# A change to a kernel

A Trainium2 kernel in Tile. Each change is traced through the code before it is run; then its result is given, and at the end why.

## The inputs

From the reference program:

~~~python
kernel_name = 'mk_perceiver_d1_seqx_r2_31ae89'
~~~

The reference program's inputs, by name, type and shape:

~~~text
x: float32 [16, 128, 512]
ctx_1024: float32 [16, 2048, 512]
L0_attn_Wq_down: float32 [512, 1024]
L0_attn_Wk_down: float32 [512, 1024]
L0_attn_Wv_down: float32 [512, 1024]
L0_attn_Wq_up_c: float32 [64, 16]
L0_attn_Wq_up_e: float32 [64, 16]
L0_attn_Wk_up_c: float32 [64, 16]
L0_attn_Wk_up_e: float32 [64, 16]
L0_attn_Wv_up: float32 [64, 32]
L0_attn_Wc: float32 [512, 512]
L0_ffn_Wr: float32 [8, 512]
L0_ffn_A: float32 [8, 64, 512]
L0_ffn_Bw: float32 [8, 512, 64]
~~~

## The kernel

This version passes the check below.

~~~python
import math
from contextlib import ExitStack
import numpy as np
import concourse.bass as bass
import concourse.tile as tile
from concourse import bacc, mybir
from concourse._compat import with_exitstack
from concourse.bass_utils import run_bass_kernel_spmd
F32 = mybir.dt.float32
F32R = mybir.dt.float32r
AF = mybir.ActivationFunctionType
ALU = mybir.AluOpType
AX = mybir.AxisListType
PSUM = bass.MemoryType.PSUM
DRAM = bass.MemoryType.DRAM
P = 128
B, S, V, D = 16, 128, 2048, 512
H, L, DH = 16, 64, 32
DE = DH // 2
E, R = 8, 64
KC = D // P
VC = V // 512
HC = H // 4
GB = 4
EPS = 1e-5
SCALE = 1.0 / math.sqrt(DH)
NEG = -1e30
C_ID, C_MASK, C_COS, C_SIN, C_RANK = 0, 128, 256, 272, 288
C_N = 296
POOL_T = (3, 7)
POOL_N = (3, 7)
AHEAD = 2
def constants():
    c = np.zeros((P, C_N), np.float32)
    c[:, C_ID : C_ID + P] = np.eye(P)
    c[:, C_MASK : C_MASK + P] = np.where(np.tril(np.ones((S, S), bool)), 0.0, NEG)
    inv = (1.0 / np.float32(10000.0) ** (np.arange(0, DE, 2, dtype=np.float32) / DE)).astype(np.float32)
    freqs = np.arange(S, dtype=np.float32)[:, None] * inv[None, :]
    emb = np.concatenate((freqs, freqs), axis=-1)
    c[:, C_COS : C_COS + DE] = np.cos(emb)
    c[:, C_SIN : C_SIN + DE] = np.sin(emb) * np.tile(np.array([-1.0, 1.0], np.float32), DE // 2)
    c[:, C_RANK : C_RANK + E] = np.arange(E, 0, -1)
    return c
class Split:
    def __init__(self, hi, lo):
        self.hi, self.lo = hi, lo
    def __getitem__(self, at):
        return Split(self.hi[at], self.lo[at])
    def flat(self, pattern):
        return Split(self.hi.rearrange(pattern), self.lo.rearrange(pattern))
@with_exitstack
def perceiver_block(ctx: ExitStack, tc: tile.TileContext, io: dict, out: bass.AP):
    nc = tc.nc
    const = ctx.enter_context(tc.tile_pool(name="const", bufs=1))
    sb = ctx.enter_context(tc.tile_pool(name="sb", bufs=1))
    ps = ctx.enter_context(tc.tile_pool(name="ps", bufs=1, space=PSUM))
    dram = ctx.enter_context(tc.tile_pool(name="dram", bufs=1, space=DRAM))
    BUFS = {
        "stage": 4, "ctx_hi": 5, "ctx_lo": 5, "sc": 2,
        "pT_hi": 2, "pT_lo": 2, "x": 2, "h": 1, "h1": 1, "hT_hi": 1, "hT_lo": 1, "hT1_hi": 1, "hT1_lo": 1, "x1": 3, "f2k": 2, "vv": 2,
        "qk": 1, "qT_hi": 1, "qT_lo": 1, "att": 3, "aT": 2,
    }
    def new(tag, shape, name, dt=F32):
        return sb.tile(shape, dt, tag=tag, name=name, bufs=BUFS.get(tag, 2))
    PBUFS = {
        "sc": 2, "trB": 1, "av": 1, "tr": 2, "acc": 2}
    def bank(tag, name):
        return ps.tile([P, 512], F32, tag=tag, name=name, bufs=PBUFS[tag])
    def new_split(tag, shape, name):
        return Split(
            new(f"{tag}_hi", shape, f"{name}_hi", F32R), new(f"{tag}_lo", shape, f"{name}_lo", F32R)
        )
    def split(dst, src, low=None):
        nc.scalar.copy(dst.hi, src)
        (low or nc.vector).tensor_tensor(dst.lo, src, dst.hi.bitcast(F32), ALU.subtract)
    def product(acc, a, b, start, stop):
        nc.tensor.matmul(acc, a.hi, b.hi, start=start, stop=False)
        nc.tensor.matmul(acc, a.hi, b.lo, start=False, stop=False)
        nc.tensor.matmul(acc, a.lo, b.hi, start=False, stop=stop)
    cst = const.tile([P, C_N], F32, name="cst")
    nc.sync.dma_start(cst, io["consts"])
    ident = cst[:, C_ID : C_ID + P]
    mask = cst[:, C_MASK : C_MASK + S]
    mhalf = const.tile([P, 1], F32, name="mhalf")
    nc.gpsimd.memset(mhalf, -0.5)
    kb = Split(
        const.tile([P, HC, 4, S], F32R, name="kb_hi"), const.tile([P, HC, 4, S], F32R, name="kb_lo")
    )
    nc.gpsimd.memset(kb.hi.bitcast(F32), 0.0)
    nc.gpsimd.memset(kb.lo.bitcast(F32), 0.0)
    spill = dram.tile([B, S, D], F32, name="spill")
    rest_of = dram.tile([B, S, D], F32, name="rest_of")
    w_r = const.tile([P, KC, E], F32, name="w_r")
    nc.gpsimd.dma_start(w_r, io["WrT"].rearrange("(c p) n -> p c n", p=P))
    def small(n, tag, name, parts=P):
        return new(tag, [parts, n], name)
    def layernorm(src, name, tag="h"):
        stats = small(6, "stats", f"st_{name}")
        nc.vector.bn_stats(stats, src)
        mv = small(2, "mv", f"mv_{name}")
        nc.vector.bn_aggr(mv, stats)
        rstd = small(1, "rstd", f"rs_{name}")
        nc.gpsimd.tensor_scalar_add(rstd, mv[:, 1:2], EPS)
        nc.gpsimd.tensor_tensor(rstd, rstd, mhalf, ALU.pow)
        h = new(tag, [P, D], f"h_{name}")
        nc.vector.tensor_scalar(h, src, mv[:, 0:1], rstd, ALU.subtract, ALU.mult)
        return h
    def turned(src, name, at=0, tag="tr"):
        tr = bank(tag, f"tr_{name}")
        for c in range(4):
            nc.tensor.transpose(
                tr[:, c * P : (c + 1) * P], src[:, at + c * P : at + (c + 1) * P], ident
            )
        return tr
    def blocks(tr):
        return tr.rearrange("p (c t) -> p c t", c=4)
    w = {}
    def load_weights():
        for n in "qkvc":
            w[n] = Split(
                const.tile([P, KC, D], F32R, name=f"w_{n}_hi", tag=f"w_{n}_hi", bufs=1),
                const.tile([P, KC, D], F32R, name=f"w_{n}_lo", tag=f"w_{n}_lo", bufs=1),
            ) if n != "c" else None
        ups = {}
        for n in "qkv":
            up = ups[n] = const.tile([P, 2 * DH], F32, name=f"up_{n}")
            nc.gpsimd.memset(up, 0.0)
            for j in range(2):
                rows, at = slice(j * L, (j + 1) * L), j * DH
                if n == "v":
                    nc.gpsimd.dma_start(up[rows, at : at + DH], io["Wv_up"])
                else:
                    nc.gpsimd.dma_start(up[rows, at : at + DE], io[f"W{n}_up_c"])
                    nc.gpsimd.dma_start(up[rows, at + DE : at + DH], io[f"W{n}_up_e"])
        for n in "qkv":
            down = []
            for g, part in enumerate(("hi", "lo")):
                t = const.tile([P, 4, D], F32, tag=f"w_c_{part}", name=f"down_{n}_{g}", bufs=1)
                nc.sync.dma_start(
                    t, io[f"W{n}_downT"][g * 512 : (g + 1) * 512].rearrange("(a p) c -> p a c", p=P)
                )
                down.append(t)
            yield
            for c in range(KC):
                fold = bank("acc", f"fold_{n}_{c}")
                for pair in range(H // 2):
                    nc.tensor.matmul(
                        fold[:, pair * 2 * DH : (pair + 1) * 2 * DH],
                        down[pair // 4][:, pair % 4, c * P : (c + 1) * P],
                        ups[n],
                        start=True,
                        stop=True,
                    )
                split(w[n][:, c, :], fold)
                yield
        w["c"] = Split(
            const.tile([P, KC, D], F32R, name="w_c_hi", tag="w_c_hi", bufs=1),
            const.tile([P, KC, D], F32R, name="w_c_lo", tag="w_c_lo", bufs=1),
        )
        for i in range(2):
            t = new("stage", [P, 2, D], f"wc_{i}")
            nc.sync.dma_start(t, io["Wc"].rearrange("(c p) n -> p c n", p=P)[:, 2 * i : 2 * i + 2])
            split(w["c"][:, 2 * i : 2 * i + 2, :], t)
        yield
    class Stream:
        def __init__(self, tag, source, pool_parts):
            self.tag, self.source, self.pool_parts = tag, source, pool_parts
            self.ready, self.n = {}, 0
        def get(self, k):
            while self.n < min(k + 1 + AHEAD, 2 * VC * B):
                i = self.n
                t = new("stage", [P, 2, 512], f"{self.tag}_st_{i}")
                nc.sync.dma_start(t, self.source(*divmod(i, 2 * VC)))
                s = new_split("ctx", [P, 2, 512], f"{self.tag}_{i}")
                split(s, t, nc.gpsimd if i % (2 * VC) in self.pool_parts else None)
                self.ready[i] = s
                self.n += 1
            return self.ready.pop(k)
    def source_T(b, i):
        v, half = divmod(i, 2)
        return io["ctxT"][b, half * 256 : (half + 1) * 256, v * 512 : (v + 1) * 512].rearrange(
            "(c p) n -> p c n", p=P
        )
    def source_N(b, i):
        return io["ctx"][b, i * 256 : (i + 1) * 256].rearrange("(j p) d -> p j d", p=P)
    stream_T = Stream("ctxT", source_T, POOL_T)
    stream_N = Stream("ctx", source_N, POOL_N)
    state, tokens, heads = {}, {}, {}
    def scores(b):
        x = new("x", [P, D], f"x_{b}")
        nc.sync.dma_start(x, io["x"][b])
        h = layernorm(x, f"1_{b}", "h1")
        yield
        hT = new_split("hT1", [P, KC, S], f"hT1_{b}")
        split(hT, blocks(turned(h, f"1_{b}", 0, "trB")))
        yield
        sc = []
        mx = small(VC, "mx", f"mx_{b}")
        for v in range(VC):
            acc = bank("sc", f"psc_{b}_{v}")
            if v % 2 == 0:
                sc.append(new("sc", [P, 1024], f"sc_{b}_{v}"))
            for half in range(2):
                ct = stream_T.get((b * VC + v) * 2 + half)
                for j in range(2):
                    c = 2 * half + j
                    product(acc, hT[:, c, :], ct[:, j, :], c == 0, c == KC - 1)
                if half == 1:
                    nc.vector.tensor_scalar(
                        sc[-1][:, v % 2 * 512 : (v % 2 + 1) * 512], acc, 1.0, None, ALU.mult, ALU.max,
                        accum_out=mx[:, v : v + 1],
                    )
                yield
        nm = small(1, "nm", f"nm_{b}")
        nc.vector.tensor_reduce(nm, mx, AX.X, ALU.max, negate=True)
        parts = small(2, "parts", f"parts_{b}")
        for i in range(2):
            nc.scalar.activation(sc[i], sc[i], AF.Exp, bias=nm, accum_out=parts[:, i : i + 1])
        den = small(1, "den", f"den_{b}")
        nc.gpsimd.tensor_tensor(den, parts[:, :1], parts[:, 1:], ALU.add)
        rden = small(1, "rden", f"rden_{b}")
        nc.vector.reciprocal(rden, den)
        state[b] = (sc, rden)
        yield
    def gather(b):
        sc, rden = state.pop(b)
        def turn(v):
            pT = new_split("pT", [P, 4, P], f"pT_{b}_{v}")
            split(pT, blocks(turned(sc[v // 2], f"p_{b}_{v}", v % 2 * 512, "trB")))
            return pT
        acc = bank("av", f"av_{b}")
        ahead = turn(0)
        yield
        for v in range(VC):
            now = ahead
            if v == VC - 1:
                x = new("x", [P, D], f"xx_{b}")
                nc.sync.dma_start(x, io["x"][b])
            for half in range(2):
                ct = stream_N.get((b * VC + v) * 2 + half)
                for j in range(2):
                    n = 2 * half + j
                    product(
                        acc, now[:, n, :], ct[:, j, :],
                        v == 0 and n == 0, v == VC - 1 and n == 3,
                    )
                if half == 0 and v + 1 < VC:
                    ahead = turn(v + 1)
                yield
        x1 = new("x1", [P, D], f"x1_{b}")
        nc.vector.scalar_tensor_tensor(x1, acc, rden, x, ALU.mult, ALU.add)
        tokens[b] = x1
        yield
    def project(b):
        x1 = tokens.pop(b)
        h = layernorm(x1, f"2_{b}")
        hT = new_split("hT", [P, KC, S], f"hT2_{b}")
        yield
        split(hT, blocks(turned(h, f"2_{b}")))
        yield
        qk = new("qk", [P, 2, D], f"qk_{b}")
        vv = new("vv", [P, D], f"vv_{b}")
        for i, n in enumerate("qkv"):
            acc = bank("acc", f"{n}_{b}")
            for c in range(KC):
                product(acc, hT[:, c, :], w[n][:, c, :], c == 0, c == KC - 1)
                if c == 1:
                    yield
            nc.scalar.copy(vv if n == "v" else qk[:, i, :], acc)
            if n == "k":
                e = qk.rearrange("p i (h f) -> p (i h) f", f=DH)[:, :, DE:]
                rot = new("f2k", [P, 2 * H, DE], f"rot_{b}")
                for odd in range(2):
                    nc.gpsimd.tensor_tensor(
                        rot[:, :, odd::2],
                        e[:, :, 1 - odd :: 2],
                        cst[:, None, C_SIN + odd : C_SIN + DE : 2].to_broadcast([P, 2 * H, DE // 2]),
                        ALU.mult,
                    )
                nc.vector.tensor_tensor(
                    e, e, cst[:, None, C_COS : C_COS + DE].to_broadcast([P, 2 * H, DE]), ALU.mult
                )
                nc.vector.tensor_tensor(e, e, rot, ALU.add)
            yield
        qT = new_split("qT", [P, HC, S], f"qT_{b}")
        split(qT, blocks(turned(qk[:, 0, :], f"q_{b}")))
        kT = blocks(turned(qk[:, 1, :], f"k_{b}"))
        for j in range(4):
            rows = slice(j * DH, (j + 1) * DH)
            split(kb[rows, :, j, :], kT[rows])
        heads[b] = (x1, qT, vv)
        yield
    def attend(b):
        x1, qT, vv = heads.pop(b)
        nmx = small(H, "nmx", f"nmx_{b}")
        sm = small(H, "sm", f"sm_{b}")
        rsm = small(H, "rsm", f"rsm_{b}")
        atts = []
        for c in range(HC):
            acc = bank("acc", f"pss_{b}_{c}")
            product(acc, qT[:, c, :], kb[:, c].flat("p h t -> p (h t)"), True, True)
            att = new("att", [P, 4, S], f"att_{b}_{c}")
            hs = slice(4 * c, 4 * c + 4)
            for i in range(4):
                nc.vector.tensor_tensor_reduce(
                    att[:, i, :], acc[:, i * S : (i + 1) * S], mask, 1.0, -3e38, ALU.add, ALU.max,
                    accum_out=nmx[:, 4 * c + i : 4 * c + i + 1],
                )
            nc.vector.tensor_scalar_mul(nmx[:, hs], nmx[:, hs], -SCALE)
            for i in range(4):
                at = 4 * c + i
                nc.scalar.activation(
                    att[:, i, :], att[:, i, :], AF.Exp,
                    bias=nmx[:, at : at + 1], scale=SCALE, accum_out=sm[:, at : at + 1],
                )
            nc.vector.reciprocal(rsm[:, hs], sm[:, hs])
            nc.gpsimd.tensor_tensor(
                att, att, rsm[:, hs, None].to_broadcast([P, 4, S]), ALU.mult
            )
            atts.append(att)
            yield
        acc = bank("acc", f"y_{b}")
        for c in range(HC):
            aT = new("aT", [P, 4, S], f"aT_{b}_{c}")
            nc.scalar.copy(
                aT, blocks(turned(atts[c].rearrange("p h t -> p (h t)"), f"a_{b}_{c}"))
            )
            for j in range(4):
                at = c * P + j * DH
                nc.tensor.matmul(
                    acc[j * DH : (j + 1) * DH, c * P : (c + 1) * P],
                    vv[:, at : at + DH], aT[:, j, :], start=True, stop=True,
                )
            yield
        yT = new_split("hT", [P, HC, S], f"yT_{b}")
        split(yT, blocks(acc))
        acc = bank("acc", f"o_{b}")
        yield
        for c in range(HC):
            product(acc, yT[:, c, :], w["c"][:, c, :], c == 0, c == HC - 1)
        x2 = new("f2k", [P, D], f"x2_{b}")
        nc.vector.tensor_tensor(x2, acc, x1, ALU.add)
        nc.gpsimd.dma_start(spill[b], x2)
        yield
    def load_experts():
        for n, key in (("a", "AT"), ("b", "BT")):
            w[n] = []
            for i in range(2):
                t = new("stage", [P, 2, D], f"w{n}_{i}")
                nc.sync.dma_start(t, io[key].rearrange("(c p) n -> p c n", p=P)[:, 2 * i : 2 * i + 2])
                s = new_split("ctx", [P, 2, D], f"w_{n}_{i}")
                split(s, t)
                w[n].append(s)
        yield
    def prepare(b0):
        shape = [P, KC, GB, S]
        n = "kq"[b0 // GB % 2]
        hT = Split(
            const.tile(shape, F32R, tag=f"w_{n}_hi", name=f"hT3_hi_{b0}", bufs=1),
            const.tile(shape, F32R, tag=f"w_{n}_lo", name=f"hT3_lo_{b0}", bufs=1),
        )
        first = small(KC * GB, "first", f"first_{b0}")
        for g in range(GB):
            x2 = new("x", [P, D], f"x3_{b0}_{g}")
            nc.sync.dma_start(x2, spill[b0 + g])
            h = layernorm(x2, f"3_{b0}_{g}", "h1")
            r = new("hT1_hi", [P, D], f"res_{b0}_{g}")
            nc.gpsimd.tensor_tensor(r, x2, h, ALU.add)
            nc.sync.dma_start(rest_of[b0 + g], r)
            split(hT[:, :, g, :], blocks(turned(h, f"3_{b0}_{g}", 0, "trB")))
            yield
        first = first.rearrange("p (c g) -> p c g", c=KC)
        nc.gpsimd.tensor_tensor(
            first, hT.hi[:, :, :, 0].bitcast(F32), hT.lo[:, :, :, 0].bitcast(F32), ALU.add
        )
        lg = bank("av", f"lg_{b0}")
        for c in range(KC):
            nc.tensor.matmul(
                lg[:GB, :E], first[:, c, :], w_r[:, c, :], start=(c == 0), stop=(c == KC - 1)
            )
        def tiny(n, tag):
            return sb.tile([GB, n], F32, tag=f"g_{tag}", name=f"g_{tag}_{b0}", bufs=1)
        rank = cst[:GB, C_RANK : C_RANK + E]
        z = tiny(E, "z")
        nc.vector.tensor_copy(z, lg[:GB, :E])
        top, best = [], []
        for n in range(2):
            m, key, k, one = tiny(1, f"m{n}"), tiny(E, f"key{n}"), tiny(1, f"k{n}"), tiny(E, f"one{n}")
            nc.vector.tensor_reduce(m, z, AX.X, ALU.max)
            nc.vector.scalar_tensor_tensor(key, z, m, rank, ALU.is_equal, ALU.mult)
            nc.vector.tensor_reduce(k, key, AX.X, ALU.max)
            nc.vector.tensor_scalar(one, rank, k, None, ALU.is_equal)
            top.append(m)
            best.append(one)
            if n == 0:
                rest = tiny(E, "rest")
                nc.vector.scalar_tensor_tensor(rest, one, -3e38, z, ALU.mult, ALU.add)
                z = rest
        nm, ex, dn = tiny(1, "nm"), tiny(1, "ex"), tiny(1, "dn")
        nc.vector.tensor_scalar_mul(nm, top[0], -1.0)
        nc.scalar.activation(ex, top[1], AF.Exp, bias=nm)
        nc.vector.tensor_scalar_add(dn, ex, 1.0)
        nc.vector.reciprocal(dn, dn)
        gate = tiny(E, "gate")
        nc.vector.scalar_tensor_tensor(gate, best[1], ex, best[0], ALU.mult, ALU.add)
        wide = new("hT1_lo", [GB, E, R], f"wide_{b0}")
        nc.vector.tensor_scalar(wide, gate[:, :, None].to_broadcast([GB, E, R]), dn, None, ALU.mult)
        yield
        gp = bank("av", f"gp_{b0}")
        for m in range(KC):
            nc.tensor.matmul(
                gp[:, m * GB : (m + 1) * GB],
                wide.rearrange("b e r -> b (e r)")[:, m * P : (m + 1) * P],
                ident[:GB, :GB],
                start=True,
                stop=True,
            )
        gT = small(KC * GB, "gT", f"gT_{b0}")
        nc.vector.tensor_copy(gT, gp[:, : KC * GB])
        group[b0] = (hT, gT)
        yield
    def experts(b0):
        hT, gT = group.pop(b0)
        mid = []
        for m in range(KC):
            if m % 2 == 0:
                pair = Split(
                    new("stage", [P, 2, GB, S], f"mid_hi_{b0}_{m}", F32R),
                    new("stage", [P, 2, GB, S], f"mid_lo_{b0}_{m}", F32R),
                )
            acc = bank("sc", f"mid_{b0}_{m}")
            for c in range(KC):
                product(
                    acc,
                    w["a"][c // 2][:, c % 2, m * P : (m + 1) * P],
                    hT[:, c].flat("p g t -> p (g t)"),
                    c == 0,
                    c == KC - 1,
                )
            gated = new("pT_lo", [P, GB, S], f"gated_{b0}_{m}")
            nc.vector.tensor_tensor(
                gated,
                acc.rearrange("p (g t) -> p g t", g=GB),
                gT[:, m * GB : (m + 1) * GB, None].to_broadcast([P, GB, S]),
                ALU.mult,
            )
            split(pair[:, m % 2], gated)
            mid.append(pair[:, m % 2])
            yield
        for g in range(GB):
            acc = bank("sc", f"ffn_{b0}_{g}")
            for m in range(KC):
                product(acc, mid[m][:, g, :], w["b"][m // 2][:, m % 2, :], m == 0, m == KC - 1)
            res = new("pT_hi", [P, D], f"back_{b0}_{g}")
            nc.sync.dma_start(res, rest_of[b0 + g])
            o = new("vv", [P, D], f"out_{b0}_{g}")
            nc.vector.tensor_tensor(o, acc, res, ALU.add)
            nc.gpsimd.dma_start(out[b0 + g], o)
            yield
    def run(jobs):
        steps = []
        for n, (g, count, start, end) in enumerate(jobs):
            steps += [(start + (k + 0.5) / count * (end - start), n, g) for k in range(count)]
            steps.append((end, n, g))
        for _, _, g in sorted(steps, key=lambda s: s[:2]):
            next(g, None)
        for g, *_ in jobs:
            for _ in g:
                raise AssertionError("a job has more steps than it said")
    group = {}
    folding = load_weights()
    jobs = [(folding, 16, 0.0, 1.6)]
    for b in range(B):
        jobs += [
            (scores(b), 11, b - 0.25, b + 1.0),
            (gather(b), 10, b + 1.1, b + 2.15),
            (project(b), 9, b + 2.25, b + 3.0),
            (attend(b), 10, b + 3.1, b + 4.0),
        ]
    t = B + 1.2
    jobs.append((load_experts(), 1, t, t))
    for n in range(B // GB):
        jobs.append((prepare(n * GB), 7, t, t + 0.4))
        t = max(t + 0.4, B + 1.5)
        jobs.append((experts(n * GB), 9, t, t + 0.5))
        t += 0.1 if n + 2 < B // GB else 1.0
    run(jobs)
def kernel(**inputs):
    def laid(a):
        return np.ascontiguousarray(a)
    p = {k.removeprefix("L0_attn_").removeprefix("L0_ffn_"): np.asarray(v) for k, v in inputs.items()}
    arrays = {
        "x": laid(p["x"]),
        "ctx": laid(p["ctx_1024"]),
        "ctxT": laid(p["ctx_1024"].transpose(0, 2, 1)),
        "Wq_downT": laid(p["Wq_down"].T),
        "Wk_downT": laid(p["Wk_down"].T),
        "Wv_downT": laid(p["Wv_down"].T),
        "Wq_up_c": laid(p["Wq_up_c"]),
        "Wq_up_e": laid(p["Wq_up_e"]),
        "Wk_up_c": laid(p["Wk_up_c"]),
        "Wk_up_e": laid(p["Wk_up_e"]),
        "Wv_up": laid(p["Wv_up"]),
        "Wc": laid(p["Wc"]),
        "WrT": laid(p["Wr"].T),
        "AT": laid(p["A"].reshape(E * R, D).T),
        "BT": laid(p["Bw"].transpose(0, 2, 1).reshape(E * R, D)),
        "consts": constants(),
    }
    nc = bacc.Bacc("TRN2", target_bir_lowering=False, num_devices=1)
    io = {
        n: nc.dram_tensor(f"in_{n}_dram", a.shape, F32, kind="ExternalInput").ap()
        for n, a in arrays.items()
    }
    out = nc.dram_tensor("out_0_dram", (B, S, D), F32, kind="ExternalOutput").ap()
    with tile.TileContext(nc, schedule_with_timeline_sim=True) as tc:
        perceiver_block(tc, io, out)
    r = run_bass_kernel_spmd(nc, [{f"in_{n}_dram": a for n, a in arrays.items()}], core_ids=[0])
    return r.results[0]["out_0_dram"]
~~~

## The check

Each version is built for the chip and then run in the instruction-level simulator with its race detector on. The run must end, and the outputs must be finite and agree with the reference within bounds. A version can fail by a data race, a semaphore race, a deadlock, NaN or inf, wrong values, a read of memory that it has not written, or a refusal by the build. The simulator fills memory that was never written with NaN and refuses most reads of bytes that still belong to an earlier tile. Tile gives a tile its slot at its first write; tiles of one tag take their slots in the order in which the code first writes them, while other ready work may be reordered; a deadlock over slots is found when the kernel is built. The race detector takes semaphore waits and drains, with what follows from them, as order. Queue order serves between TensorE's matmuls and transposes, except in the row-tile case below; on another engine it does not order a compute instruction's write after an earlier compute instruction's read, whatever the distance. It also counts as data races, when nothing orders them, two engines on one PSUM bank and 32-partition quadrant, reads included; two matmuls from different row tiles of one tiling mode into one bank and quadrant; and two Pool instructions in which different Q7 cores both read or both write the same 16 partitions, the cores being counted from each operand's start partition. A wait on an engine's compute instruction covers its earlier compute instructions. Most reads of SBUF or PSUM bytes last written under another tensor's name are refused, padding included.

## Change 1, to the kernel above

~~~diff
--- before.py
+++ after.py
@@ -56,6 +56,7 @@
     ps = ctx.enter_context(tc.tile_pool(name="ps", bufs=1, space=PSUM))
     dram = ctx.enter_context(tc.tile_pool(name="dram", bufs=1, space=DRAM))
     BUFS = {
+        "yT_hi": 1, "yT_lo": 1,
         "stage": 4, "ctx_hi": 5, "ctx_lo": 5, "sc": 2,
         "pT_hi": 2, "pT_lo": 2, "x": 2, "h": 1, "h1": 1, "hT_hi": 1, "hT_lo": 1, "hT1_hi": 1, "hT1_lo": 1, "x1": 3, "f2k": 2, "vv": 2,
         "qk": 1, "qT_hi": 1, "qT_lo": 1, "att": 3, "aT": 2,
@@ -63,6 +64,7 @@
     def new(tag, shape, name, dt=F32):
         return sb.tile(shape, dt, tag=tag, name=name, bufs=BUFS.get(tag, 2))
     PBUFS = {
+        "yT_hi": 1, "yT_lo": 1,
         "sc": 2, "trB": 1, "av": 1, "tr": 2, "acc": 2}
     def bank(tag, name):
         return ps.tile([P, 512], F32, tag=tag, name=name, bufs=PBUFS[tag])
@@ -86,12 +88,9 @@
     kb = Split(
         const.tile([P, HC, 4, S], F32R, name="kb_hi"), const.tile([P, HC, 4, S], F32R, name="kb_lo")
     )
-    nc.gpsimd.memset(kb.hi.bitcast(F32), 0.0)
-    nc.gpsimd.memset(kb.lo.bitcast(F32), 0.0)
     spill = dram.tile([B, S, D], F32, name="spill")
     rest_of = dram.tile([B, S, D], F32, name="rest_of")
     w_r = const.tile([P, KC, E], F32, name="w_r")
-    nc.gpsimd.dma_start(w_r, io["WrT"].rearrange("(c p) n -> p c n", p=P))
     def small(n, tag, name, parts=P):
         return new(tag, [parts, n], name)
     def layernorm(src, name, tag="h"):
@@ -116,6 +115,8 @@
         return tr.rearrange("p (c t) -> p c t", c=4)
     w = {}
     def load_weights():
+        nc.gpsimd.memset(kb.hi.bitcast(F32), 0.0)
+        nc.gpsimd.memset(kb.lo.bitcast(F32), 0.0)
         for n in "qkvc":
             w[n] = Split(
                 const.tile([P, KC, D], F32R, name=f"w_{n}_hi", tag=f"w_{n}_hi", bufs=1),
@@ -128,10 +129,10 @@
             for j in range(2):
                 rows, at = slice(j * L, (j + 1) * L), j * DH
                 if n == "v":
-                    nc.gpsimd.dma_start(up[rows, at : at + DH], io["Wv_up"])
+                    nc.sync.dma_start(up[rows, at : at + DH], io["Wv_up"])
                 else:
-                    nc.gpsimd.dma_start(up[rows, at : at + DE], io[f"W{n}_up_c"])
-                    nc.gpsimd.dma_start(up[rows, at + DE : at + DH], io[f"W{n}_up_e"])
+                    nc.sync.dma_start(up[rows, at : at + DE], io[f"W{n}_up_c"])
+                    nc.sync.dma_start(up[rows, at + DE : at + DH], io[f"W{n}_up_e"])
         for n in "qkv":
             down = []
             for g, part in enumerate(("hi", "lo")):
@@ -332,7 +333,7 @@
                     vv[:, at : at + DH], aT[:, j, :], start=True, stop=True,
                 )
             yield
-        yT = new_split("hT", [P, HC, S], f"yT_{b}")
+        yT = new_split("yT", [P, HC, S], f"yT_{b}")
         split(yT, blocks(acc))
         acc = bank("acc", f"o_{b}")
         yield
@@ -343,6 +344,7 @@
         nc.gpsimd.dma_start(spill[b], x2)
         yield
     def load_experts():
+        nc.sync.dma_start(w_r, io["WrT"].rearrange("(c p) n -> p c n", p=P))
         for n, key in (("a", "AT"), ("b", "BT")):
             w[n] = []
             for i in range(2):
@@ -353,12 +355,18 @@
                 w[n].append(s)
         yield
     def prepare(b0):
-        shape = [P, KC, GB, S]
-        n = "kq"[b0 // GB % 2]
-        hT = Split(
-            const.tile(shape, F32R, tag=f"w_{n}_hi", name=f"hT3_hi_{b0}", bufs=1),
-            const.tile(shape, F32R, tag=f"w_{n}_lo", name=f"hT3_lo_{b0}", bufs=1),
-        )
+        shape = [P, 2, GB, S]
+        hT = []
+        for i in range(2):
+            if b0 // GB % 2:
+                hi, lo = (
+                    const.tile(shape, F32R, tag=f"w_{'qk'[i]}_{n}", name=f"hT3_{n}_{b0}_{i}", bufs=1)
+                    for n in ("hi", "lo")
+                )
+            else:
+                hi = new("sc", shape, f"hT3_hi_{b0}_{i}", F32R)
+                lo = new(("sc", "ctx_lo")[i], shape, f"hT3_lo_{b0}_{i}", F32R)
+            hT.append(Split(hi, lo))
         first = small(KC * GB, "first", f"first_{b0}")
         for g in range(GB):
             x2 = new("x", [P, D], f"x3_{b0}_{g}")
@@ -367,12 +375,18 @@
             r = new("hT1_hi", [P, D], f"res_{b0}_{g}")
             nc.gpsimd.tensor_tensor(r, x2, h, ALU.add)
             nc.sync.dma_start(rest_of[b0 + g], r)
-            split(hT[:, :, g, :], blocks(turned(h, f"3_{b0}_{g}", 0, "trB")))
+            tr = blocks(turned(h, f"3_{b0}_{g}", 0, "trB"))
+            for i in range(2):
+                split(hT[i][:, :, g, :], tr[:, 2 * i : 2 * i + 2])
             yield
         first = first.rearrange("p (c g) -> p c g", c=KC)
-        nc.gpsimd.tensor_tensor(
-            first, hT.hi[:, :, :, 0].bitcast(F32), hT.lo[:, :, :, 0].bitcast(F32), ALU.add
-        )
+        for i in range(2):
+            nc.gpsimd.tensor_tensor(
+                first[:, 2 * i : 2 * i + 2],
+                hT[i].hi[:, :, :, 0].bitcast(F32),
+                hT[i].lo[:, :, :, 0].bitcast(F32),
+                ALU.add,
+            )
         lg = bank("av", f"lg_{b0}")
         for c in range(KC):
             nc.tensor.matmul(
@@ -433,7 +447,7 @@
                 product(
                     acc,
                     w["a"][c // 2][:, c % 2, m * P : (m + 1) * P],
-                    hT[:, c].flat("p g t -> p (g t)"),
+                    hT[c // 2][:, c % 2].flat("p g t -> p (g t)"),
                     c == 0,
                     c == KC - 1,
                 )
@@ -469,21 +483,26 @@
                 raise AssertionError("a job has more steps than it said")
     group = {}
     folding = load_weights()
-    jobs = [(folding, 16, 0.0, 1.6)]
+    jobs = [(folding, 16, -0.1, 0.9)]
+    first = [
+        ((-0.6, 0.5), (0.5, 1.1), (1.1, 1.6), (1.6, 2.2)),
+        ((0.6, 1.5), (1.5, 2.2), (2.25, 2.9), (2.9, 3.6)),
+        ((1.4, 2.4), (2.5, 3.4), (3.5, 4.2), (4.25, 5.0)),
+    ]
     for b in range(B):
-        jobs += [
-            (scores(b), 11, b - 0.25, b + 1.0),
-            (gather(b), 10, b + 1.1, b + 2.15),
-            (project(b), 9, b + 2.25, b + 3.0),
-            (attend(b), 10, b + 3.1, b + 4.0),
-        ]
-    t = B + 1.2
-    jobs.append((load_experts(), 1, t, t))
-    for n in range(B // GB):
-        jobs.append((prepare(n * GB), 7, t, t + 0.4))
-        t = max(t + 0.4, B + 1.5)
-        jobs.append((experts(n * GB), 9, t, t + 0.5))
-        t += 0.1 if n + 2 < B // GB else 1.0
+        o = b - 0.6
+        times = ((o - 0.25, o + 1.0), (o + 1.1, o + 2.15), (o + 2.25, o + 3.0), (o + 3.1, o + 4.0))
+        if b < len(first):
+            times = first[b]
+        for job, count, when in zip((scores, gather, project, attend), (11, 10, 9, 10), times):
+            jobs.append((job(b), count, *when))
+    t = B - 0.6
+    jobs.append((load_experts(), 1, t + 0.9, t + 0.9))
+    for n, (p0, p1, e0, e1) in enumerate(
+        ((1.16, 1.4, 1.4, 1.9), (1.5, 1.9, 1.9, 2.4), (2.0, 2.4, 2.4, 2.9), (3.05, 3.3, 3.3, 3.9))
+    ):
+        jobs.append((prepare(n * GB), 7, t + p0, t + p1))
+        jobs.append((experts(n * GB), 9, t + e0, t + e1))
     run(jobs)
 def kernel(**inputs):
     def laid(a):
~~~

### Trace

1. The diff, in order.
 - `BUFS`: adds tags yT_hi and yT_lo, one slot each. `"sc": 2` is unchanged.
 - `PBUFS`: adds two keys that no `bank` call uses.
 - The kb memsets move into `load_weights`; the `w_r` DMA moves into `load_experts` and onto sync.
 - The `up` DMAs move from gpsimd to sync.
 - `attend`: yT takes its own tags instead of hT.
 - `prepare`: hT becomes two Splits of `[P, 2, GB, S]`, on tags sc and ctx_lo for even groups and w_q/w_k for odd groups. The splits into it, the `first` adds and the `experts` read follow the new indices.
 - The job times change for all jobs.

2. The moved kb memsets. `nc.gpsimd.memset(kb.hi.bitcast(F32), 0.0)` now runs at the first step of `folding`, at -0.1 + 0.5/16, about -0.07. The first access to kb is in project(0), which starts at 1.1, so the memset is traced first and the dependency is recorded. The off-diagonal zeros are therefore in place before `attend` reads them. This closes.

3. The moved DMAs. Each `up` tile gets `nc.gpsimd.memset(up, 0.0)` before its sync DMAs, and Tile orders a write after a write across queues. These are plain copies with no cast, so the Trainium skill's DMA page allows them from SP. `w_r` is written in `load_experts` at 15.4 + 0.9 = 16.3 and first read by the `lg` matmul in prepare(0), which starts at 16.56. Both close.

4. Are the weights written before project(0)? The folding job has 16 steps from -0.1 to 0.9, and project(0) starts at 1.1. `w["c"]` is replaced in the same job before attend(0) at 1.6. This closes.

5. Space, because yT adds 2 × 2048 = 4096 bytes.
 - const: cst 1184, mhalf 32 padded, kb 16384, w_r 128, eight weight halves 65536, three `up` tiles 768. Total 84032.
 - sb, large tags: stage 16384, ctx 40960, sc 8192, pT 8192, x 4096, h and h1 4096, hT 4096, hT1 4096, x1 6144, f2k 4096, vv 4096, qk 4096, qT 4096, att 6144, aT 4096. Total 122880.
 - sb, small tags: 8 × 2 × 32 = 512, plus first 128, nmx/sm/rsm 384 and gT 128, giving 1152. About 14 tiny tiles add 448.
 - With yT, sb is 122880 + 1152 + 448 + 4096 = 128576. The sum with const is 212608, against about 212,800. It fits by about 200 bytes, and the new hT tiles add no tag: `[P, 2, GB, S]` is 2·4·128·4 = 4096 bytes, equal to an sc or ctx slot and below a w slot's 8192.

6. `load_experts` at 16.3 against gather(15), which runs from 15.5 to 16.55. Gather step 7 is at 15.5 + 7.5/10·1.05 = 16.29, so only the step with the last half-tile is left, and AHEAD = 2 has already staged that tile. Four expert tiles plus that one fill five ctx slots. The later hT3 ctx_lo tile follows the release of the last N tile. This closes.

7. The slots of hT in prepare(0), where `b0 // GB % 2` is 0. The lines are `hi = new("sc", shape, ...)` and `lo = new(("sc", "ctx_lo")[i], shape, ...)`.
 - i = 0: hi on sc, lo on sc.
 - i = 1: hi on sc, lo on ctx_lo.
 That is three tiles of SBUF tag sc, and `new` uses `bufs=BUFS.get(tag, 2)`, which is 2 for sc. The PSUM tag of the same name is in a different pool.

8. Can the third sc tile take a slot that another tile gives back in time? The score tiles of b = 15 are released once gather(15) has transposed them, which leaves two slots. At g = 0 the loop `for i in range(2): split(hT[i][:, :, g, :], tr[...])` first writes hT3_hi_0_0 (slot 0), then hT3_lo_0_0 (slot 1), then hT3_hi_0_1, which needs slot 0 or 1 released.
 A release follows all accessors of the tile. hT3_hi_0_0 and hT3_lo_0_0 are still to be written at g = 1, 2, 3, then read by the `first` add and by every `product` of `experts` with c = 0, 1 for m = 0 to 3.

9. Could reordering finish those accessors before hT3_hi_0_1 is written? The g = 1 write reads a transpose in `bank("trB", ...)`, which has one slot. That slot is held by the g = 0 transpose, whose release needs its read by `split(hT[1]...)`, and that split first needs hT3_hi_0_1's slot.
 So the g = 1 transpose waits for the trB release, which waits for the hi_0_1 slot, which waits for the release of hi_0_0 or lo_0_0, which waits for the g = 1 write. The cycle closes within one group and no choice of order breaks it.
 A second cycle lies in `experts`: the m = 0 group needs hT[1] at c = 2, while m = 3 must still read hT[0], and only two PSUM sc banks exist.

10. Odd groups. prepare(4) uses w_q_hi, w_q_lo, w_k_hi and w_k_lo, four separate tags holding one tile each. Their first writes wait for project(15)'s reads of those weights, and the tags of project(15) do not wait on prepare(4). No cycle appears there. prepare(8) repeats the three-sc pattern of prepare(0).

11. The remaining reads. In `experts`, `hT[c // 2][:, c % 2]` gives pairs (0,0), (0,1), (1,0), (1,1), which match `tr[:, 2 * i : 2 * i + 2]`. The `first` slices cover 0:2 and 2:4. Values would be right if the kernel could be scheduled.

12. Weighing. Space is tight but fits, and the moved writes all precede their reads. The fault of steps 7 to 9 holds on every schedule: three simultaneously live tiles on two slots, with each release waiting on work behind the blocked first write. The forecast is a deadlock over slots, found when the kernel is built.

Verdict before the run: it deadlocks (chance of passing: 3 in 100).

### Result

The version deadlocked.

~~~text
DeadlockException: Deadlock detected!
Tile tr_3_0_1_7890 (needed by I-7891, InstMatmult from kernel.py::110) is waiting for a slot of tag 'trB' of pool 'ps' (bufs=1); all of that tag's slots are held by tr_3_0_0_7867.
Tile hT3_hi_0_1_7850 (needed by I-7874, InstTensorCopy from kernel.py::76) is waiting for a slot of tag 'sc' of pool 'sb' (bufs=2); all of that tag's slots are held by hT3_hi_0_0_7848, hT3_lo_0_0_7849.
Tile x3_4_0_8118 (needed by I-8119, InstDMACopy from kernel.py::373) is waiting for a slot of tag 'x' of pool 'sb' (bufs=2); all of that tag's slots are held by x3_0_2_7915, x3_0_3_7938.
Tile h_3_0_2_7924 (needed by I-7925, InstTensorScalarPtr from kernel.py::105) is waiting for a slot of tag 'h1' of pool 'sb' (bufs=1); all of that tag's slots are held by h_3_0_1_7885.
Tile mv_2_15_7963 (needed by I-7964, InstBNStatsAggregate from kernel.py::100) is waiting for a slot of tag 'mv' of pool 'sb' (bufs=2); all of that tag's slots are held by mv_3_0_2_7919, mv_3_0_3_7942.
Tile att_14_3_8044 (needed by I-8045, InstCustomDveAnt from kernel.py::306) is waiting for a slot of tag 'att' of pool 'sb' (bufs=3); all of that tag's slots are held by att_14_0_7836, att_14_1_7903, att_14_2_8014.
If the tiles on a line above must be live at the same time, raise bufs= for their tag or give some of them another tag.
  line 535, in kernel: with tile.TileContext(nc, schedule_with_timeline_sim=True) as tc:
~~~

## Trying a fix

Steps 7 to 9 found this. hT3_hi_0_1_7850 waits on 'sc' (bufs=2), held by hT3_hi_0_0_7848 and hT3_lo_0_0_7849, while tr_3_0_1_7890 waits behind tr_3_0_0_7867 on 'trB'. The fourth tile already uses ctx_lo; the third needs the matching spare ctx_hi slot.

~~~diff
--- before.py
+++ after.py
@@ -365,5 +365,5 @@
                 )
             else:
-                hi = new("sc", shape, f"hT3_hi_{b0}_{i}", F32R)
+                hi = new(("sc", "ctx_hi")[i], shape, f"hT3_hi_{b0}_{i}", F32R)
                 lo = new(("sc", "ctx_lo")[i], shape, f"hT3_lo_{b0}_{i}", F32R)
             hT.append(Split(hi, lo))
~~~

Even groups now put two tiles on sc, one on ctx_hi and one on ctx_lo. Four expert tiles leave one of five slots in each ctx tag, free once gather(15) reads its last tile. The group at 8 starts after experts(0) ends. No bytes are added, so the about 200 spare remain. The remaining risk is prepare(4), whose w_q and w_k tiles wait for project(15) reads traced later, but project(15) waits on none of its slots. Chance of passing: 90 in 100.

The patched version passed the check.

The run confirms that the program is ordered, builds and passes, so the patch cures the fault for the check; the patched version was not run on a chip. One line serves both even groups, 0 and 8. The patch adds no order beyond slot reuse and undoes no part of the change. Its one price is the fifth ctx_hi slot, which an even group holds until its `experts` job has read it; no stream tile needs it by then.

## Why change 1 failed

Tiles that must be live together need as many slots as there are tiles, since a slot returns only after the last access of the tile in it. Before the change each group built one hi tile and one lo tile, each on its own `w_q` or `w_k` tag with one slot, so no tile of a group waited for another of the same group.

The waits on x, h1, mv and att are likely consequences of the cycle.

On a chip. The build stops while the instructions are being ordered, so no program exists and nothing reaches a chip.

The trace in hindsight. The forecast was right. Steps 7 to 9 decided it, with the trB link as the part that no reordering could break. The space sum of step 5 recounts to 212608 against about 212,800.

Step 6 is false in a detail: "only the step with the last half-tile is left". After 16.3 gather(15) has two steps left, that one at about 16.39 and the `x1` step at about 16.50; the five ctx slots still fit.

The pass of the patched version settles the doubts on space, on odd groups and on the moved memsets and DMAs, as parts of one program and not each alone. The second cycle of step 9, in `experts`, comes from the same three tiles; the patched version lacks it.

To carry over. When one long-lived tile is replaced by several on borrowed tags, count per tag how many must be live at once against its `bufs`, and check whether the work that would release one needs another's first write.
